# A change to a kernel

A Trainium2 kernel in raw Bass. Each change is traced through the code before it is run; then its result is given, and at the end why.

## The inputs

The reference program's inputs, by name, type and shape:

~~~text
x: float32 [4, 512, 256]
ctx_1024: float32 [4, 512, 256]
g_xattn: float32 [1]
g_ffn: float32 [1]
L0_xattn_Wq: float32 [16, 256, 16]
L0_xattn_bq: float32 [16, 16]
L0_xattn_Wk: float32 [16, 256, 16]
L0_xattn_bk: float32 [16, 16]
L0_xattn_Wv: float32 [16, 256, 16]
L0_xattn_bv: float32 [16, 16]
L0_xattn_Wo: float32 [256, 256]
L0_xattn_bo: float32 [256]
L0_ffn_gate_kernel: float32 [256, 8]
L0_ffn_w0_kernel: float32 [8, 256, 512]
L0_ffn_w1_kernel: float32 [8, 256, 512]
L0_ffn_wo_kernel: float32 [8, 512, 256]
~~~

## The kernel

This version passes the check below. Parts that the changes do not touch are left out, as marked.

~~~python
import concourse.bass as bass
from concourse import mybir
from contextlib import ExitStack
F32 = mybir.dt.float32
F16 = mybir.dt.float16
I32 = mybir.dt.int32
U32 = mybir.dt.uint32
ALU = mybir.AluOpType
ACT = mybir.ActivationFunctionType
AX_X = mybir.AxisListType.X
# ... lines 11 to 16 stand in the diff
    B, _, S = ctxT.shape
    KD = D // P
    TT = S // P
    TILES = TOKENS // P
    H = 16
    DH = D // H
    G = 4
    NG = H // G
    VW = DH + 1
    KS_ROWS = 3 * DH
    SLOTS = NG * TT
    _, NE = gate.shape
    HID = w0.shape[2]
    KH = HID // P
    REGION = TOKENS
    NT = (2 * TOKENS + NE * (P - 1)) // P
    SPARE = (NE - 1) * REGION + NT * P
    SCORE_SCALE = 1.0 / (float(DH) ** 0.5 * WSCALE * WSCALE)
    with ExitStack() as ctx:
        def sb(name, shape, dt):
            return ctx.enter_context(nc.sbuf_tensor(name, shape, dt))
        def psum(name, shape, dt=F32):
            return ctx.enter_context(nc.psum_tensor(name, shape, dt))
        def sem(name):
            return ctx.enter_context(nc.semaphore(name))
        ident = sb("ident", [P, P], F32)
        WE = sb("WE", [P, NE, 6, KD * HID], F16)
        last_expert = WE[:, NE - 1, :, :].rearrange("p a n -> p (a n)")
        X = sb("X", [P, TILES, D], F32)
        stage = sb("stage", [P, 4, KD, D], F32)
        wh = sb("wh", [P, 4, KD, D], F16)
        wl = sb("wl", [P, 4, KD, D], F16)
        bq_s = sb("bq_s", [P, 2, 2], F32)
        bv_b = sb("bv_b", [P, D], F32)
        bo_b = sb("bo_b", [P, D], F32)
# ... lines 52 to 54 left out
        st6 = sb("st6", [P, TILES, 6], F32)
        mv = sb("mv", [P, TILES, 2], F32)
        sd = sb("sd", [P, TILES], F32)
        nw = sb("nw", [P, 2, TILES], F32)
        rstd = sb("rstd", [P, TILES], F32)
        xn = sb("xn", [P, TT, D], F32)
        xth = sb("xth", [P, KD, S], F16)
        xtl = sb("xtl", [P, KD, S], F16)
        c32 = sb("c32", [P, KD, S], F32)
        cth = last_expert[:, 4096:5120].rearrange("p (k s) -> p k s", k=KD)
        ctl = last_expert[:, 5120:6144].rearrange("p (k s) -> p k s", k=KD)
# ... lines 66 to 80 stand in the diff
        earlier = sb("earlier", [P, P], F16)
        ones = sb("ones", [P, P], F16)
        iota_e = sb("iota_e", [P, NE], F32)
        iota_t = sb("iota_t", [1, NT], F32)
        entry = sb("entry", [P, TILES, 2, 2], I32)
        weight = entry[:, :, :, 1].bitcast(F32)
        lg = sb("lg", [P, TT, NE], F32)
        m8 = sb("m8", [P, TT, 8], F32)
        i8 = sb("i8", [P, TT, 8], U32)
        idf = sb("idf", [P, TT, 2], F32)
        pick = sb("pick", [P, 2, TILES, NE], F32)
        both = sb("both", [P, TT, NE], F16)
# ... lines 93 to 97 left out
        chosen = sb("chosen", [P, TT, NE], F32)
        slot = sb("slot", [P, 2, TILES], I32)
        cnt = sb("cnt", [P, NE], F32)
        cnt_i = sb("cnt_i", [P, 2, NE], I32)
        ntile = sb("ntile", [P, NE], F32)
# ... lines 103 to 114 stand in the diff
        ysb = Ef[:, 2560:3072].rearrange("p (b n) -> p b n", b=2)
# ... lines 116 to 121 stand in the diff
        rows_d = nc.dram_tensor("rows_by_token", (TOKENS + P, D), F32, kind="Internal").ap()
        slot_d = nc.dram_tensor("entry_by_slot", (SPARE, 2), I32, kind="Internal").ap()
        SC = psum("SC", [P, 2, 2, S])
        PV = psum("PV", [P, S])
        NB = 3
        WB = psum("WB", [P, NB, 512])
        HB = SC
        TX, TM, YB = WB[:, 0, :], WB[:, 1, :], (WB[:, 2, :], PV)
# ... lines 130 to 137 left out
        s_vone = sem("value_ones_set")
        s_wh = sem("weight_high_parts_made")
        s_wl = sem("weight_low_parts_made")
# ... lines 141 to 145 left out
        s_xn = sem("rows_normalised")
        s_xbo = sem("output_bias_added")
        s_fill = sem("work_bank_filled")
        s_free = sem("work_bank_emptied")
        s_dve = sem("vector_step_done")
        s_pool = sem("pool_step_done")
        s_stack = [sem(f"group{g}_stacked") for g in range(NG)]
# ... lines 153 to 158 stand in the diff
        s_gate = sem("router_weights_loaded")
        s_gsplit = sem("router_weights_split")
        s_slotno = sem("slot_numbers_made")
        s_const = sem("router_constants_made")
        s_zero = sem("token_table_cleared")
# ... lines 164 to 170 left out
        s_xn2 = sem("expert_input_normalised")
        s_share = sem("choices_weighed")
        s_slot = sem("slots_numbered")
        s_idput = sem("tokens_placed")
# ... lines 175 to 197 left out
        slot_units = {s: [] for s in range(-1, B * SLOTS + 12)}
        def place(s, *unit):
            slot_units[s].append(unit)
        for b in range(B):
            base = SLOTS * (b - 1)
            at = (lambda o: -1) if b == 0 else (lambda o: base + o)
            if b == 0:
                for c in range(2):
                    place(-1, "k", b, c)
            for k in range(KD):
                place(at(0 + k), "xt", b, k)
            for c in range(2):
                if b:
                    place(at(2 + c), "k", b, c)
                place(at(2 + c), "q", b, c)
            for h in range(2):
                place(at(4 + h), "v", b, h)
        early = {(0, 0): (-1, -1), (0, 1): (0, 2), (0, 2): (2, 5), (0, 3): (5, 8)}
        for b in range(B):
            for g in range(NG):
                home = SLOTS * b + 4 * g
                first, last = early.get((b, g), (home - 10, home - 7))
                for n in range(TT * G):
                    place(first + (last - first + 1) * n // (TT * G), "max", b, g, n // G, n % G)
                place(last, "mt", b, g)
                place(home + 5, "ot", b, g)
# ... lines 224 to 236 stand in the diff
            eng.wait_ge(s_free, number[unit] + 1)
        def part_slot(n):
            return 3 * n + 1
        def context_slot(b):
            return SLOTS * (b - 2) + 7
# ... lines 242 to 247 left out
        def _(sp):
            xr = x.rearrange("(t p) d -> p t d", p=P)
            sp.dma_start(X[:, 0:TT, :], xr[:, 0:TT, :]).then_inc(s_x0, 16)
# ... lines 251 to 256 left out
            sp.dma_start(X[:, TT:TILES, :], xr[:, TT:TILES, :]).then_inc(s_x, 16)
            for t, v in ((bv_b, bv), (bo_b, bo)):
                sp.dma_start(t[:, :], v.rearrange("(a n) -> a n", a=1).broadcast_to([P, D])).then_inc(s_small, 16)
            sp.dma_start(g32[:, :, :], gate.rearrange("(k p) n -> p k n", p=P)).then_inc(s_gate, 16)
            for n, v in enumerate((g_xattn, g_ffn)):
                sp.dma_start(gains[:, n:n + 1], v.rearrange("(a n) -> a n", a=1).broadcast_to([P, 1])).then_inc(s_small, 16)
            def stack(b, g):
                if b:
                    sp.wait_ge(s_score, 2 * (SLOTS * (b - 1) + TT * (g + 1)))
                if g == 0:
                    emptied(sp, "q", b, 1)
                for r in range(2):
                    i = 2 * g + r
                    for t, (dst, parts) in enumerate(((QS, (0, 0, 1)), (KS, (0, 1, 0)))):
                        for o, hl in enumerate(parts):
                            row = 64 * r + DH * o
                            sp.dma_start(dst[row:row + DH, 2 * g:2 * g + 2, :],
                                         nat[DH * i:DH * i + DH, t, hl, :, :]).then_inc(s_stack[g], 16)
# ... lines 275 to 280 left out
            def store_rows(b, g):
                sp.wait_ge(s_xn2, b + 1)
                sp.dma_start(rows_d[0:TOKENS, :].rearrange("(t p) d -> p t d", p=P)[:, TT * b:TT * (b + 1), :],
                             xn[:, :, :]).then_inc(s_rows, 16)
            def clear(b, g):
                sp.wait_ge(s_empty, 1)
                sp.wait_ge(s_const, 1)
                sp.dma_start(slot_d.rearrange("(p n) a -> p n a", p=P), empty).then_inc(s_zero, 16)
                sp.dma_start(rows_d[TOKENS:TOKENS + P, :], nil).then_inc(s_zero, 16)
                sp.dma_start(out[TOKENS:TOKENS + P, :], nil).then_inc(s_zero, 16)
            def store_base(b, g):
                emptied(sp, "wo", b, 1)
                sp.dma_start(out[0:TOKENS, :].rearrange("(t p) d -> p t d", p=P)[:, TT * b:TT * (b + 1), :],
# ... lines 294 to 301 stand in the diff
                    jobs.append((early.get((b, g), (0, home - 7))[1], 1, maxima, b, g))
            for _, _, job, b, g in sorted(jobs, key=lambda j: (j[0], j[1], j[3], j[4])):
                job(b, g)
            def load_entries(i, lane):
                at = sp.value_load(tile_s[0:1, bass.ds(i, 1)], min_val=0, max_val=SPARE - P)
                if since(i, NL):
                    sp.wait_ge(s_ids[lane], (i - lane) * (16 // NL))
                sp.dma_start(filled[:, bass.ds(i, 1), :], slot_d[bass.ds(at, P), :].rearrange(
                    "p (a c) -> p a c", a=1)).then_inc(s_ids[lane], 16)
            sp.wait_ge(s_idput, 16 * 2 * TILES)
# ... lines 312 to 314 left out
            whole = NT // NL * NL
# ... lines 316 to 318 left out
            for i in range(whole, NT):
                load_entries(i, i % NL)
            sp.wait_ge(s_base, 16 * B)
            sp.wait_ge(s_add, 16 * NT)
        @block.gpsimd
        def _(pool):
            steps = [0]
            def step(ins):
                steps[0] += 1
                ins.then_inc(s_pool, 1)
                pool.wait_ge(s_pool, steps[0])
            pool.dma_start(c32[:, :, :], ctxT[0].rearrange("(k p) s -> p k s", p=P)).then_inc(s_ctx, 16)
            step(nc.gpsimd.memset(ident[:, :], 0.0))
            nc.gpsimd.affine_select(out=ident[:, :], in_=ident[:, :], compare_op=ALU.not_equal, fill=1.0,
                                    base=0, pattern=[[-1, P]], channel_multiplier=1).then_inc(s_ident, 1)
            pool.wait_ge(s_ident, 1)
            nc.gpsimd.memset(KS[32:64, :, :], -MSCALE).then_inc(s_vone, 1)
# ... lines 336 to 343 stand in the diff
            def constants():
                step(nc.gpsimd.memset(ones[:, :], 1.0))
                step(nc.gpsimd.memset(earlier[:, :], 1.0))
                step(nc.gpsimd.affine_select(out=earlier[:, :], in_=earlier[:, :], compare_op=ALU.is_gt, fill=0.0,
# ... lines 348 to 350 left out
                step(nc.gpsimd.iota(iota_t[:, :], pattern=[[1, NT]], base=0, channel_multiplier=0,
# ... lines 352 to 354 left out
                nc.gpsimd.iota(entry[:, :, :, 0], pattern=[[P, TILES], [0, 2]], base=0,
                               channel_multiplier=1).then_inc(s_const, 1)
            def load_part(n):
                e, m = divmod(n, 3)
                src = (w0, w1, wo)[m][e]
                pool.dma_start(part_stage(n).rearrange("p (k n) -> p k n", n=src.shape[1]),
                               src.rearrange("(k p) n -> p k n", p=P)).then_inc(s_we[n % 2], 16)
            def low_part(n):
                e, m = divmod(n, 3)
                if n == 0:
                    pool.wait_ge(s_wl, 2)
                    load_part(0)
                    load_part(1)
                pool.wait_ge(s_w16, n + 1)
                nc.gpsimd.tensor_tensor(WE[:, e, 2 * m + 1, :], part_stage(n), WE[:, e, 2 * m, :],
                                        ALU.subtract).then_inc(s_wsplit, 1)
                pool.wait_ge(s_wsplit, n + 1)
                load_part(n + 2)
            def low_context(b):
                pool.wait_ge(s_cth, b + 1)
                nc.gpsimd.tensor_tensor(ctl[:, :, :], c32[:, :, :], cth[:, :, :], ALU.subtract).then_inc(s_ctsplit, 1)
                if b + 1 < B:
                    pool.wait_ge(s_ctsplit, b + 1)
                    pool.dma_start(c32[:, :, :], ctxT[b + 1].rearrange("(k p) s -> p k s", p=P)).then_inc(s_ctx, 16)
            def output_bias(b):
                pool.wait_ge(s_xn, b + 1)
                if b == 0:
                    pool.wait_ge(s_bias, 1)
# ... lines 383 to 410 stand in the diff
                    pool.wait_ge(s_tx, i - 1)
                pool.indirect_dma_start(xg[:, i % 2, :], None, rows_d[:, :], bass.IndirectOffsetOnAxis(
                    filled[:, i, 0:1].bitcast(U32), 0)).then_inc(s_xg[i % 2], 16)
            def scatter(i):
# ... lines 415 to 417 left out
                pool.indirect_dma_start(out[:, :], bass.IndirectOffsetOnAxis(filled[:, i, 0:1].bitcast(U32), 0),
                                        ysb[:, i % 2, :], None, compute_op=ALU.add).then_inc(s_add, 16)
            pool.wait_ge(s_rows, 16 * B)
            pool.wait_ge(s_base, 16 * B)
            pool.wait_ge(s_pv, B * SLOTS)
            LAG = 6
            for i in range(NT + LAG):
                if i < NT:
# ... lines 426 to 429 left out
        def _(act):
            def copy_output(act, q):
# ... lines 432 to 434 left out
                nc.scalar.activation(OT[:, q % 2, :], PV[:, :], ACT.Copy).then_inc(s_ot, 1)
# ... lines 436 to 438 left out
            def choice_exp(b):
                act.wait_ge(s_gap, b + 1)
                nc.scalar.activation(egap[:, :], gap[:, :], ACT.Exp).then_inc(s_egap, 1)
            def high_context(b):
                act.wait_ge(s_ctx, 16 * (b + 1))
                if b:
                    emptied(act, "v", b - 1, 1)
                nc.scalar.activation(cth[:, :, :], c32[:, :, :], ACT.Copy).then_inc(s_cth, 1)
            def high_part(n):
# ... lines 448 to 453 stand in the diff
            nc.scalar.activation(wh[:, 0:2, :, :], stage[:, 0:2, :, :], ACT.Copy, scale=WSCALE).then_inc(s_wh, 1)
            high_context(0)
            for n, (lo, hi) in enumerate(((0, TT), (TT, TILES))):
                act.wait_ge(s_stats, n + 1)
                nc.scalar.activation(sd[:, lo:hi], nw[:, 0, lo:hi], ACT.Sqrt).then_inc(s_sqrt, 1)
                if n == 0:
                    act.wait_ge(s_w2, 16 * 2)
                    nc.scalar.activation(wh[:, 2:4, :, :], stage[:, 2:4, :, :], ACT.Copy, scale=WSCALE).then_inc(s_wh, 1)
# ... lines 462 to 464 left out
            act.wait_ge(s_zero, 16 * 3)
            parts = {part_slot(n): n for n in range(3 * (NE - 1))}
            contexts = {context_slot(b): b for b in range(2, B)}
            for n in range(2 * B * SLOTS):
# ... lines 469 to 486 stand in the diff
                act.wait_ge(s_we[(3 * NE - 3 + n) % 2], 16 * ((3 * NE - 3 + n) // 2 + 1))
                if n == 0:
                    emptied(act, "v", B - 1, 1)
                nc.scalar.activation(WE[:, NE - 1, 2 * n, :], part_stage(3 * NE - 3 + n), ACT.Copy,
                                     scale=WSCALE).then_inc(s_last_high, 1)
            second_norm(B - 1)
            choice_exp(B - 1)
            def hidden(i, par):
# ... lines 495 to 497 left out
                nc.scalar.activation(silu[:, par, :], HB[:, par, 0, :], ACT.Silu, scale=1.0 / WSCALE).then_inc(s_silu, 1)
            def output(i, par):
# ... lines 500 to 502 left out
                nc.scalar.activation(ysb[:, par, :], YB[par][:, 0:D], ACT.Copy,
                                     scale=filled[:, bass.ds(i, 1), 1].bitcast(F32)).then_inc(s_ysb, 1)
            def expert_step(i, par):
                if not (isinstance(i, int) and i >= NT):
# ... lines 507 to 511 left out
            with act.Fori(4, NT - 1, 2) as i:
                for o in range(2):
                    expert_step(i + o, o)
            for i in range(NT - 1, NT + 2):
                expert_step(i, i % 2)
        @block.vector
        def _(dve):
            steps = [0]
            def step(ins):
                steps[0] += 1
                ins.then_inc(s_dve, 1)
                dve.wait_ge(s_dve, steps[0])
            def stats(lo, hi, ready):
                for t in range(lo, hi):
                    last = nc.vector.bn_stats(st6[:, t, :], X[:, t, :])
                step(last)
                for t in range(lo, hi):
                    last = nc.vector.bn_aggr(mv[:, t, :], st6[:, t, :])
                step(last)
                nc.vector.tensor_scalar(nw[:, 0, lo:hi], mv[:, lo:hi, 1], EPS, None, ALU.add).then_inc(ready, 1)
            def inverse_deviation(lo, hi, s_root, n):
                dve.wait_ge(s_root, n)
                v, a, r = nw[:, 0, lo:hi], nw[:, 1, lo:hi], rstd[:, lo:hi]
                step(nc.vector.reciprocal(r, sd[:, lo:hi]))
                step(nc.vector.tensor_tensor(a, r, r, ALU.mult))
# ... lines 537 to 543 stand in the diff
                else:
                    if b:
                        dve.wait_ge(s_fill, number["xt", b - 1, 1] + 1)
                    stored = b - 2
                if stored > 0:
# ... lines 549 to 556 stand in the diff
                return WB[:, n % NB, :]
            def split(high, low, src):
                step(nc.vector.tensor_copy(high, src))
                return nc.vector.tensor_tensor(low, src, high, ALU.subtract)
            def low_weights(n):
                dve.wait_ge(s_wh, n + 1)
                two = slice(2 * n, 2 * n + 2)
                nc.vector.scalar_tensor_tensor(out=wl[:, two, :, :].rearrange("p a k n -> p (a k n)"),
                                               in0=stage[:, two, :, :].rearrange("p a k n -> p (a k n)"), scalar=WSCALE,
                                               in1=wh[:, two, :, :].rearrange("p a k n -> p (a k n)"),
                                               op0=ALU.mult, op1=ALU.subtract).then_inc(s_wl, 1)
            def last_low(n):
                dve.wait_ge(s_last_high, n + 1)
# ... lines 570 to 575 stand in the diff
                    dve.wait_ge(s_slot, b)
                first = nc.vector.tensor_scalar(lg[:, :, :].rearrange("p t e -> p (t e)"), src[:, 0:TT * NE],
                                                1.0 / WSCALE, None, ALU.mult)
                step(first)
                for t in range(TT):
                    last = nc.vector.max(m8[:, t, :], lg[:, t, :])
                step(last)
                nc.vector.tensor_tensor(gap[:, :], m8[:, :, 1], m8[:, :, 0], ALU.subtract).then_inc(s_gap, 1)
# ... lines 584 to 587 left out
                for k in range(2):
                    last = nc.vector.tensor_tensor(
                        pick[:, k, TT * b:TT * (b + 1), :], iota_e[:, :].rearrange("p (a e) -> p a e", a=1).broadcast_to([P, TT, NE]),
                        idf[:, :, k:k + 1].broadcast_to([P, TT, NE]), ALU.is_equal)
                step(last)
                return nc.vector.tensor_tensor(both[:, :, :], pick[:, 0, TT * b:TT * (b + 1), :],
                                               pick[:, 1, TT * b:TT * (b + 1), :], ALU.add)
            def weigh_choices(b):
                dve.wait_ge(s_egap, b + 1)
                step(nc.vector.tensor_scalar(den[:, :], egap[:, :], 1.0, None, ALU.add))
                step(nc.vector.reciprocal(den[:, :], den[:, :]))
                step(nc.vector.tensor_scalar(weight[:, TT * b:TT * (b + 1), 0], den[:, :], tg[:, 1:2],
                                             1.0 / (WSCALE * WSCALE), ALU.mult, ALU.mult))
                nc.vector.tensor_tensor(weight[:, TT * b:TT * (b + 1), 1], weight[:, TT * b:TT * (b + 1), 0],
                                        egap[:, :], ALU.mult).then_inc(s_share, 1)
            def number_slots(b, src):
                ranks = src[:, 0:TT * NE].rearrange("p (t e) -> p t e", t=TT)
                step(nc.vector.tensor_tensor(slot_of[:, :, :], ranks, next_slot[:, :].rearrange(
                    "p (a e) -> p a e", a=1).broadcast_to([P, TT, NE]), ALU.add))
                for k in range(2):
                    step(nc.vector.tensor_tensor(chosen[:, :, :], slot_of[:, :, :],
                                                 pick[:, k, TT * b:TT * (b + 1), :], ALU.mult))
                    step(nc.vector.reduce_sum(slots_f[:, k, TT * b:TT * (b + 1)], chosen[:, :, :], AX_X))
                nc.vector.tensor_copy(slot[:, :, TT * b:TT * (b + 1)], slots_f[:, :, TT * b:TT * (b + 1)]).then_inc(s_slot, 1)
                dve.wait_ge(s_slot, b + 1)
                return nc.vector.tensor_tensor(next_slot[:, :], src[:, TT * NE:TT * NE + NE], next_slot[:, :], ALU.add)
            def list_tiles():
                emptied(dve, "rank", B - 1)
                one = slice(0, 1)
                step(nc.vector.scalar_tensor_tensor(out=cnt[:, :], in0=iota_e[:, :], scalar=-float(REGION),
                                                    in1=next_slot[:, :], op0=ALU.mult, op1=ALU.add))
                step(nc.vector.tensor_scalar(cnt_i[:, 0, :], cnt[:, :], float(P - 1), None, ALU.add))
# ... lines 620 to 624 left out
                while reach < NE:
                    a, z = cum[:, side, :], cum[:, 1 - side, :]
                    nc.vector.tensor_copy(z[:, 0:reach], a[:, 0:reach])
                    step(nc.vector.tensor_tensor(z[:, reach:NE], a[:, reach:NE], a[:, 0:NE - reach], ALU.add))
                    side, reach = 1 - side, 2 * reach
                wide = [1, NT, NE - 1]
                step(nc.vector.tensor_tensor(
                    before[:, 0, :, :], cum[one, side, 0:NE - 1].rearrange("p (a e) -> p a e", a=1).broadcast_to(wide),
                    iota_t[:, :].rearrange("p (t a) -> p t a", a=1).broadcast_to(wide), ALU.is_le))
                step(nc.vector.tensor_tensor(
                    before[:, 1, :, :], before[:, 0, :, :],
                    ntile[one, 0:NE - 1].rearrange("p (a e) -> p a e", a=1).broadcast_to(wide), ALU.mult))
                step(nc.vector.reduce_sum(tile_f[:, 0:2, :], before[:, :, :, :], AX_X))
                nc.vector.tensor_copy(tile_e[:, :], tile_f[:, 0, :])
                step(nc.vector.tensor_tensor(tile_f[:, 2, :], iota_t[:, :], tile_f[:, 1, :], ALU.subtract))
                step(nc.vector.tensor_scalar(tile_f[:, 2, :], tile_f[:, 2, :], float(P), None, ALU.mult))
                nc.vector.scalar_tensor_tensor(out=tile_s[:, :], in0=tile_f[:, 0, :], scalar=float(REGION),
                                               in1=tile_f[:, 2, :], op0=ALU.mult, op1=ALU.add).then_inc(s_tiles, 1)
            nc.vector.memset(PV[:, :], 0.0).then_inc(s_pz, 1)
# ... lines 644 to 646 left out
            step(nc.vector.tensor_scalar(bq_s[:, :, :], bq_s[:, :, :], WSCALE, None, ALU.mult))
            low_weights(0)
            inverse_deviation(0, TT, s_sqrt, 1)
            normalise(0, s_xn)
# ... lines 651 to 655 left out
            step(nc.vector.tensor_scalar(tg16[:, :], tg[:, :], 1.0 / WSCALE, None, ALU.mult))
            nc.vector.tensor_scalar(bo_b[:, :], bo_b[:, :], tg[:, 0:1], None, ALU.mult).then_inc(s_bias, 1)
            dve.wait_ge(s_gate, 16)
            step(nc.vector.tensor_scalar(gh[:, :, :], g32[:, :, :], WSCALE, None, ALU.mult))
            nc.vector.scalar_tensor_tensor(out=gl[:, :, :].rearrange("p k n -> p (k n)"),
# ... lines 661 to 671 stand in the diff
                    inverse_deviation(TT, TILES, s_sqrt, 2)
                if b == B - 1 and (kind, u[-1]) in (("at", 0), ("wo", 0), ("xt2", 0)):
# ... lines 674 to 682 stand in the diff
                    t, c = "qk".index(kind), u[2]
                    if b and t == 1 and c == 0:
                        for g in range(NG):
                            dve.wait_ge(s_stack[g], 16 * 12 * b)
                    high, low = nat[:, t, 0, c, :], nat[:, t, 1, c, :]
                    step(nc.vector.tensor_scalar(high, src, bq_s[:, t, c:c + 1], None, ALU.add))
                    last = nc.vector.scalar_tensor_tensor(out=low, in0=src, scalar=bq_s[:, t, c:c + 1], in1=high,
# ... lines 690 to 703 stand in the diff
                                                src, AX_X)
                elif kind == "mt":
                    g = u[2]
                    if b:
                        dve.wait_ge(s_mrow[g], 32 * b)
                    last = nc.vector.tensor_scalar(mrow[:, g, :], WB[0:G, n % NB, :], 1.0 / MSCALE, None, ALU.mult)
                elif kind == "ot":
                    g = u[2]
                    o = src.rearrange("p (t j w) -> p t j w", t=TT, j=G)
                    if b and g == 0:
                        dve.wait_ge(s_fill, number["at", b - 1, 1] + 1)
                    if b or g:
                        emptied(dve, "ot", b - (g == 0), (g - 1) % NG)
                    step(nc.vector.reciprocal(rec[:, :, :], o[:, :, :, DH]))
                    last = nc.vector.tensor_tensor(
                        att[:, :, G * DH * g:G * DH * (g + 1)].rearrange("p t (j d) -> p t j d", j=G),
                        o[:, :, :, 0:DH],
                        rec[:, :, :].rearrange("p t (j a) -> p t j a", a=1).broadcast_to([P, TT, G, DH]), ALU.mult)
                elif kind == "at":
                    last = split(ath[:, u[2], :], atl[:, u[2], :], src)
                elif kind == "wo":
                    if u[2] == 0:
                        dve.wait_ge(s_xbo, b + 1)
                    rows = X[:, TT * b + 2 * u[2]:TT * b + 2 * u[2] + 2, :].rearrange("p t d -> p (t d)")
                    last = nc.vector.scalar_tensor_tensor(out=rows, in0=src, scalar=tg16[:, 0:1], in1=rows,
                                                          op0=ALU.mult, op1=ALU.add)
                elif kind == "xt2":
                    last = split(ath[:, u[2], :], atl[:, u[2], :], src)
                elif kind == "gate":
                    last = choose(b, src, n)
                elif kind == "rank":
                    weigh_choices(b)
                    last = number_slots(b, src)
                last.then_inc(s_free, 1)
                if kind == "wo" and u[2] == 1:
                    dve.wait_ge(s_free, n + 1)
                    stats(TT * b, TT * (b + 1), s_stats2)
            list_tiles()
            def tile_split(i, par):
# ... lines 743 to 745 left out
                nc.vector.tensor_copy(xs[:, par, 0, :], TX[:, 0:D]).then_inc(s_xhigh, 1)
                dve.wait_ge(s_xhigh, i + 1)
                nc.vector.tensor_tensor(xs[:, par, 1, :], TX[:, 0:D], xs[:, par, 0, :], ALU.subtract).then_inc(s_xs, 1)
            def middle(i, par):
# ... lines 750 to 752 left out
                nc.vector.tensor_tensor(mid[:, par, :], HB[:, par, 1, :], silu[:, par, :], ALU.mult).then_inc(s_mid, 1)
            def middle_split(i, par):
# ... lines 755 to 759 left out
                nc.vector.tensor_tensor(ms[:, par, 1, :], TM, ms[:, par, 0, :], ALU.subtract).then_inc(s_ms, 1)
# ... lines 761 to 776 left out
        def _(pe):
# ... lines 778 to 782 left out
            def unit(u):
# ... lines 784 to 786 left out
                kind, b = u[0], u[1]
                if n >= NB:
                    pe.wait_ge(s_free, n - NB + 1)
                dst = WB[:, n % NB, :]
                if kind == "xt":
                    pe.wait_ge(s_xn, b + 1)
                    for t in range(TT):
                        last = nc.tensor.transpose(dst[:, P * t:P * (t + 1)], xn[:, t, P * u[2]:P * (u[2] + 1)], ident[:, :])
                elif kind in "qk":
# ... lines 796 to 800 left out
                    if b == 0:
                        pe.wait_ge(s_wh, 1)
                        pe.wait_ge(s_wl, 1)
# ... lines 804 to 807 left out
                elif kind == "v":
                    if b == 0:
                        pe.wait_ge(s_wh, 2)
                        pe.wait_ge(s_wl, 2)
# ... lines 812 to 816 left out
                elif kind == "max":
                    _, _, g, tt, j = u
# ... lines 819 to 821 left out
                    last = nc.tensor.matmul(dst, QS[64 * r:64 * r + KS_ROWS, pair, P * tt:P * (tt + 1)],
                                            KS[64 * r:64 * r + KS_ROWS, pair, :], start=True, stop=True)
                elif kind == "mt":
                    g = u[2]
                    emptied(pe, "max", b, g, TT - 1, G - 1)
                    for t in range(TT):
                        last = nc.tensor.transpose(dst[0:G, P * t:P * (t + 1)], mx[:, g % 2, t, :], ident[:, :])
                elif kind == "ot":
# ... lines 830 to 833 left out
                elif kind == "at":
# ... lines 835 to 837 left out
                elif kind == "wo":
                    emptied(pe, "at", b, 1)
                    for tt in range(2):
                        tok = slice(P * (2 * u[2] + tt), P * (2 * u[2] + tt + 1))
                        for k in range(KD):
                            last = three(dst[:, D * tt:D * (tt + 1)], ath[:, k, tok], atl[:, k, tok],
                                         wh[:, 3, k, :], wl[:, 3, k, :], k == 0, k == KD - 1)
                elif kind == "xt2":
                    pe.wait_ge(s_xn2, b + 1)
                    for t in range(TT):
                        last = nc.tensor.transpose(dst[:, P * t:P * (t + 1)], xn[:, t, P * u[2]:P * (u[2] + 1)], ident[:, :])
                elif kind == "gate":
                    emptied(pe, "xt2", b, 1)
                    if b == 0:
                        pe.wait_ge(s_gsplit, 1)
                    for t in range(TT):
                        for k in range(KD):
                            last = three(dst[:, NE * t:NE * (t + 1)], ath[:, k, P * t:P * (t + 1)],
                                         atl[:, k, P * t:P * (t + 1)], gh[:, k, :], gl[:, k, :], k == 0, k == KD - 1)
                elif kind == "rank":
                    emptied(pe, "gate", b)
# ... lines 859 to 865 left out
            def scores(n):
                s, pp = divmod(n, 2)
                b, s = divmod(s, SLOTS)
                g, st = divmod(s, TT)
                if (st, pp) == (0, 0):
                    pe.wait_ge(s_mrow[g], 32 * (b + 1))
                if n >= 2:
                    pe.wait_ge(s_exp, n - 1)
                for r in range(2):
                    rows = slice(64 * r, 64 * r + KS_ROWS + 1)
                    last = nc.tensor.matmul(SC[:, n % 2, r, :], KS[rows, 2 * g + pp, P * st:P * (st + 1)],
                                            QS[rows, 2 * g + pp, :], start=True, stop=True)
                last.then_inc(s_score, 1)
# ... lines 879 to 895 stand in the diff
            scores(0)
            scores(1)
            for s in range(B * SLOTS):
# ... lines 899 to 911 stand in the diff
            def turn_tile(i, par):
                pe.wait_ge(s_xg[par], i * 8 - 8 * par + 16)
                if since(i, 1):
                    pe.wait_ge(s_xs, i)
                for k in range(KD):
                    last = nc.tensor.transpose(TX[:, P * k:P * (k + 1)], xg[:, par, P * k:P * (k + 1)], ident[:, :])
                last.then_inc(s_tx, 1)
            def hidden(i, par, e):
# ... lines 920 to 922 left out
                for k in range(KD):
                    xh, xl = (xs[:, par, h, P * k:P * (k + 1)] for h in range(2))
                    for m in range(2):
                        high, low = (WE[:, bass.ds(e, 1), 2 * m + h, HID * k:HID * (k + 1)].rearrange(
                            "p a n -> p (a n)") for h in range(2))
                        last = three(HB[:, par, m, :], xh, xl, high, low, k == 0, k == KD - 1)
# ... lines 929 to 936 left out
            def output(i, par, e):
# ... lines 938 to 940 left out
                for k in range(KH):
                    mh, ml = (ms[:, par, h, P * k:P * (k + 1)] for h in range(2))
                    high, low = (WE[:, bass.ds(e, 1), 4 + h, D * k:D * (k + 1)].rearrange(
                        "p a n -> p (a n)") for h in range(2))
                    last = three(YB[par][:, 0:D], mh, ml, high, low, k == 0, k == KH - 1)
                last.then_inc(s_y, 1)
            def expert(i):
                return pe.value_load(tile_e[0:1, bass.ds(i, 1)], min_val=0, max_val=NE - 1)
# ... lines 949 to 951 left out
            def expert_step(i, par):
                if not (isinstance(i, int) and i >= NT):
                    hidden(i, par, expert(i))
                if not (isinstance(i, int) and i >= NT - 1):
                    turn_tile(i + 1, 1 - par)
                if since(i, 1) and not (isinstance(i, int) and i > NT):
# ... lines 958 to 963 left out
            with pe.Fori(4, NT - 1, 2) as i:
                for o in range(2):
                    expert_step(i + o, o)
            for i in range(NT - 1, NT + 2):
                expert_step(i, i % 2)
_NAMES = ["x", "ctxT", "g_xattn", "g_ffn", "wq", "bq", "wk", "bk", "wv", "bv", "woT", "bo", "gate", "w0", "w1", "wo"]
def kernel(x, ctx_1024, g_xattn, g_ffn, L0_xattn_Wq, L0_xattn_bq, L0_xattn_Wk, L0_xattn_bk, L0_xattn_Wv, L0_xattn_bv,
# ... lines 971 to 977 left out
    B, S, D = x.shape
    H, _, DH = L0_xattn_Wq.shape
# ... lines 980 to 1002 left out
~~~

## The check

Each version is built for the chip and then run in the instruction-level simulator with its race detector on. The run must end, and the outputs must be finite and agree with the reference within bounds. A version can fail by a data race, a semaphore race, a deadlock, NaN or inf, wrong values, a read of memory that it has not written, or a refusal by the build. The simulator fills memory that was never written with NaN and refuses most reads of bytes that still belong to an earlier tile.

## Change 1, to the kernel above

~~~diff
--- before.py
+++ after.py
@@ -11,6 +11,8 @@
 P = 128
 EPS = 1e-5
 WSCALE = 16.0
+EVEN_AT, ODD_AT = 0.5, 1.0
+EXP_BIAS = 8 * 0.6931471805599453
 MSCALE = 256.0
 def program(nc, x, ctxT, g_xattn, g_ffn, wq, bq, wk, bk, wv, bv, woT, bo, gate, w0, w1, wo, out):
     TOKENS, D = x.shape
@@ -66,15 +68,16 @@
         nat = sb("nat", [P, 2, 2, 2, S], F16)
         QS = last_expert[:, 0:4096].rearrange("p (h s) -> p h s", h=H // 2)
         KS = sb("KS", [P, H // 2, S], F16)
-        V = sb("V", [P, 2, TT, H, VW], F32)
+        V = sb("V", [P, 2, 2, TT, H, VW], F16)
+        v32 = xn[:, :, :].rearrange("p (h t) d -> p h (t d)", h=2)
         mx = sb("mx", [P, 2, TT, G], F32)
         mrow = sb("mrow", [G, NG, S], F16)
-        E = sb("E", [P, 4, 2, S], F32)
+        E = sb("E", [P, 2, 2, S], F32)
+        EP = sb("EP", [P, 4, 2, 2, S], F16)
         OT = sb("OT", [P, 2, S], F32)
         rec = sb("rec", [P, TT, G], F32)
         att = sb("att", [P, TT, D], F32)
-        ath = sb("ath", [P, KD, S], F16)
-        atl = sb("atl", [P, KD, S], F16)
+        ath, atl = xth, xtl
         g32 = sb("g32", [P, KD, NE], F32)
         gh = sb("gh", [P, KD, NE], F16)
         gl = sb("gl", [P, KD, NE], F16)
@@ -103,12 +106,11 @@
         cum = sb("cum", [P, 2, NE], F32)
         attf = att[:, :, :].rearrange("p t d -> p (t d)")
         before = attf[0:1, 0:2 * NT * (NE - 1)].rearrange("p (a t e) -> p a t e", a=2, t=NT)
-        tile_f = sb("tile_f", [1, 3, NT], F32)
+        tile_f = attf[0:1, 2 * NT * (NE - 1):2 * NT * (NE - 1) + 3 * NT].rearrange("p (a t) -> p a t", a=3)
         tile_e = sb("tile_e", [1, NT], I32)
         tile_s = sb("tile_s", [1, NT], I32)
         slots_f = sb("slots_f", [P, 2, TILES], F32)
-        filled = sb("filled", [P, NT, 2], I32)
-        Ef = E[:, :, :, :].rearrange("p a b n -> p (a b n)")
+        Ef = EP[:, :, :, :, :].rearrange("p a h b n -> p (a h b n)").bitcast(F32)
         xg = Ef[:, 0:512].rearrange("p (b d) -> p b d", b=2)
         silu = Ef[:, 512:1536].rearrange("p (b n) -> p b n", b=2)
         mid = Ef[:, 1536:2560].rearrange("p (b n) -> p b n", b=2)
@@ -116,6 +118,7 @@
         natf = nat[:, :, :, :, :].rearrange("p a b c n -> p (a b c n)")
         xs = natf[:, 0:1024].rearrange("p (b h n) -> p b h n", b=2, h=2)
         ms = natf[:, 1024:3072].rearrange("p (b h n) -> p b h n", b=2, h=2)
+        filled = Ef[:, 3072:3072 + 2 * NT].bitcast(I32).rearrange("p (t a) -> p t a", a=2)
         empty = Ef[:, 0:2 * (SPARE // P)].bitcast(I32).rearrange("p (n a) -> p n a", a=2)
         slot_no = Ef[:, 512:512 + SPARE // P].bitcast(I32)
         nil = Ef[:, 1024:1024 + D]
@@ -153,6 +156,8 @@
         s_mrow = [sem(f"group{g}_maxima_placed") for g in range(NG)]
         s_score = sem("scores_done")
         s_exp = sem("exponentials_done")
+        s_even = sem("even_heads_exponentials_split")
+        s_odd = sem("odd_heads_exponentials_split")
         s_pv = sem("values_weighted")
         s_ot = sem("attention_output_copied")
         s_pz = sem("output_bank_zeroed")
@@ -224,13 +229,13 @@
         for b in range(B):
             end = SLOTS * (b + 1)
             for c in range(2):
-                place(end + 2, "at", b, c)
+                place(end + 4, "at", b, c)
             for h in range(2):
-                place(end + 3, "wo", b, h)
+                place(end + 5, "wo", b, h)
             for k in range(KD):
-                place(end + 5, "xt2", b, k)
-            place(end + 6, "gate", b)
-            place(end + 8, "rank", b)
+                place(end + 7, "xt2", b, k)
+            place(end + 8, "gate", b)
+            place(end + 10, "rank", b)
         order = [u for s in sorted(slot_units) for u in slot_units[s]]
         number = {u: n for n, u in enumerate(order)}
         def emptied(eng, *unit):
@@ -294,8 +299,8 @@
                              X[:, TT * b:TT * (b + 1), :]).then_inc(s_base, 16)
             jobs = [(-2, 3, clear, 0, 0)]
             for b in range(B):
-                jobs.append((SLOTS * (b + 1) + 5, 2, store_rows, b, 0))
-                jobs.append((SLOTS * (b + 1) + 6, 3, store_base, b, 0))
+                jobs.append((SLOTS * (b + 1) + 7, 2, store_rows, b, 0))
+                jobs.append((SLOTS * (b + 1) + 8, 3, store_base, b, 0))
                 for g in range(NG):
                     home = SLOTS * b + 4 * g
                     jobs.append((home - 12 if b else -2, 0, stack, b, g))
@@ -336,8 +341,10 @@
             pool.wait_ge(s_vone, 1)
             nc.gpsimd.memset(KS[96:128, :, :], -MSCALE).then_inc(s_vone, 1)
             pool.wait_ge(s_vone, 2)
-            nc.gpsimd.memset(V[:, :, :, :, :], 1.0).then_inc(s_vone, 1)
+            nc.gpsimd.memset(V[:, :, 0, :, :, :], WSCALE).then_inc(s_vone, 1)
             pool.wait_ge(s_vone, 3)
+            nc.gpsimd.memset(V[:, :, 1, :, :, :], 0.0).then_inc(s_vone, 1)
+            pool.wait_ge(s_vone, 4)
             step(nc.gpsimd.memset(nil, 0.0))
             step(nc.gpsimd.memset(empty, 0))
             nc.gpsimd.iota(slot_no, pattern=[[1, SPARE // P]], base=0, channel_multiplier=SPARE // P).then_inc(s_slotno, 1)
@@ -383,28 +390,35 @@
                 rows = X[:, TT * b:TT * (b + 1), :]
                 nc.gpsimd.tensor_tensor(rows, rows, bo_b[:, :].rearrange("p (a d) -> p a d", a=1).broadcast_to([P, TT, D]),
                                         ALU.add).then_inc(s_xbo, 1)
-            def place_entries(b):
-                pool.wait_ge(s_slot, b + 1)
-                if b == 0:
+            def place_entries(t):
+                pool.wait_ge(s_slot, t // TT + 1)
+                if t == 0:
                     pool.wait_ge(s_zero, 16 * 3)
-                for t in range(TT * b, TT * (b + 1)):
-                    for k in range(2):
-                        pool.indirect_dma_start(slot_d[:, :], bass.IndirectOffsetOnAxis(slot[:, k, t:t + 1].bitcast(U32), 0),
-                                                entry[:, t, k, :], None).then_inc(s_idput, 16)
+                for k in range(2):
+                    pool.indirect_dma_start(slot_d[:, :], bass.IndirectOffsetOnAxis(slot[:, k, t:t + 1].bitcast(U32), 0),
+                                            entry[:, t, k, :], None).then_inc(s_idput, 16)
+            def split_odd(n):
+                pool.wait_ge(s_exp, n + 1)
+                nc.gpsimd.tensor_tensor(EP[:, n % 4, 1, 1, :], E[:, n % 2, 1, :], EP[:, n % 4, 0, 1, :],
+                                        ALU.subtract).then_inc(s_odd, 1)
             low_context(0)
             constants()
-            jobs = [(part_slot(n), 0, low_part, n) for n in range(3 * (NE - 1))]
+            jobs = [(part_slot(n) + 1, 0, low_part, n) for n in range(3 * (NE - 1))]
+            for n in range(2 * B * SLOTS):
+                jobs.append((n / 2, -1, split_odd, n))
             for b in range(B):
                 if b:
                     jobs.append((context_slot(b), 1, low_context, b))
                 jobs.append((SLOTS * (b - 1) + 3, 2, output_bias, b))
                 if b < B - 1:
-                    jobs.append((SLOTS * (b + 1) + 9, 3, place_entries, b))
+                    for t in range(TT):
+                        jobs.append((SLOTS * (b + 1) + 11 + t, 3, place_entries, TT * b + t))
             for _, _, job, arg in sorted(jobs, key=lambda j: j[0:2]):
                 job(arg)
             pool.wait_ge(s_last_low, 1)
             load_part(3 * NE - 1)
-            place_entries(B - 1)
+            for t in range(TILES - TT, TILES):
+                place_entries(t)
             def gather(i):
                 pool.wait_ge(s_ids[i % NL], 16 * (i // NL + 1))
                 if i >= 2:
@@ -448,6 +462,7 @@
                 e, m = divmod(n, 3)
                 act.wait_ge(s_we[n % 2], 16 * (n // 2 + 1))
                 nc.scalar.activation(WE[:, e, 2 * m, :], part_stage(n), ACT.Copy, scale=WSCALE).then_inc(s_whigh, 1)
+            def scaled_part(n):
                 act.wait_ge(s_whigh, n + 1)
                 nc.scalar.activation(part_stage(n), part_stage(n), ACT.Copy, scale=WSCALE).then_inc(s_w16, 1)
             act.wait_ge(s_w, 16 * 2)
@@ -469,18 +484,25 @@
                 act.wait_ge(s_score, n + 1)
                 if n >= 4:
                     act.wait_ge(s_pv, (n - 4) // 2 + 1)
-                nc.scalar.activation(E[:, n % 4, :, :], SC[:, n % 2, :, :], ACT.Exp,
+                if n >= 2:
+                    act.wait_ge(s_even, n - 1)
+                    act.wait_ge(s_odd, n - 1)
+                nc.scalar.activation(E[:, n % 2, :, :], SC[:, n % 2, :, :], ACT.Exp, bias=EXP_BIAS,
+                                     scale=SCORE_SCALE)
+                nc.scalar.activation(EP[:, n % 4, 0, :, :], SC[:, n % 2, :, :], ACT.Exp, bias=EXP_BIAS,
                                      scale=SCORE_SCALE).then_inc(s_exp, 1)
                 s, half = divmod(n, 2)
-                if half == 1 and s % TT == 0 and s:
+                if half == 0 and s % TT == 1 and s > 1:
                     copy_output(act, s // TT - 1)
+                if half == 0 and s - 1 in parts:
+                    scaled_part(parts[s - 1])
                 if half == 1 and s in contexts:
                     high_context(contexts[s])
                 if half == 1 and s in parts:
                     high_part(parts[s])
-                if half == 1 and s >= SLOTS and s % SLOTS == 4:
+                if half == 1 and s >= SLOTS and s % SLOTS == 6:
                     second_norm(s // SLOTS - 1)
-                if half == 1 and s >= SLOTS and s % SLOTS == 7:
+                if half == 1 and s >= SLOTS and s % SLOTS == 9:
                     choice_exp(s // SLOTS - 1)
             copy_output(act, B * NG - 1)
             for n in range(3):
@@ -537,7 +559,9 @@
                 step(nc.vector.tensor_tensor(a, a, v, ALU.mult))
                 step(nc.vector.tensor_scalar(a, a, -0.5, 1.5, ALU.mult, ALU.add))
                 step(nc.vector.tensor_tensor(r, r, a, ALU.mult))
-            def normalise(b, ready):
+            def normalise(b, ready, n=0):
+                if n:
+                    dve.wait_ge(s_free, n)
                 if ready is s_xn2:
                     dve.wait_ge(s_fill, number["xt", min(b + 2, B - 1), 1] + 1)
                     stored = b
@@ -549,8 +573,8 @@
                     dve.wait_ge(s_fill, number["xt2", stored - 1, 1] + 1)
                     dve.wait_ge(s_rows, 16 * stored)
                 for t in range(TT):
-                    n = TT * b + t
-                    last = nc.vector.tensor_scalar(xn[:, t, :], X[:, n, :], mv[:, n, 0:1], rstd[:, n:n + 1],
+                    at = TT * b + t
+                    last = nc.vector.tensor_scalar(xn[:, t, :], X[:, at, :], mv[:, at, 0:1], rstd[:, at:at + 1],
                                                    ALU.subtract, ALU.mult)
                 last.then_inc(ready, 1)
             def bank(n):
@@ -570,6 +594,10 @@
                 nc.vector.scalar_tensor_tensor(out=WE[:, NE - 1, 2 * n + 1, :], in0=part_stage(3 * NE - 3 + n),
                                                scalar=WSCALE, in1=WE[:, NE - 1, 2 * n, :],
                                                op0=ALU.mult, op1=ALU.subtract).then_inc(s_last_low, 1)
+            def split_even(n):
+                dve.wait_ge(s_exp, n + 1)
+                nc.vector.tensor_tensor(EP[:, n % 4, 1, 0, :], E[:, n % 2, 0, :], EP[:, n % 4, 0, 0, :],
+                                        ALU.subtract).then_inc(s_even, 1)
             def choose(b, src, n):
                 if b:
                     dve.wait_ge(s_share, b)
@@ -661,11 +689,21 @@
                                            in0=g32[:, :, :].rearrange("p k n -> p (k n)"), scalar=WSCALE,
                                            in1=gh[:, :, :].rearrange("p k n -> p (k n)"),
                                            op0=ALU.mult, op1=ALU.subtract).then_inc(s_gsplit, 1)
+            step(nc.vector.tensor_scalar(bv_b[:, :], bv_b[:, :], WSCALE, None, ALU.mult))
             dve.wait_ge(s_const, 1)
+            exp_splits = {}
+            for s in range(B * SLOTS):
+                units = slot_units[s]
+                half = len(units) // 2
+                for m, k in ((2 * s, EVEN_AT * half), (2 * s + 1, half + ODD_AT * (len(units) - half))):
+                    n = len([u for q in slot_units for u in slot_units[q] if q < s]) + int(k)
+                    exp_splits.setdefault(n, []).append(m)
             for n, u in enumerate(order):
+                for m in exp_splits.get(n, []):
+                    split_even(m)
                 kind, b = u[0], u[1]
                 if kind == "xt" and u[2] == 0 and b:
-                    normalise(b, s_xn)
+                    normalise(b, s_xn, n)
                 if kind == "max" and u[2:] == (0, 0, 0) and b == 0:
                     dve.wait_ge(s_x, 16)
                     stats(TT, TILES, s_stats)
@@ -674,9 +712,11 @@
                     last_low(("at", "wo", "xt2").index(kind))
                 if kind == "xt2" and u[2] == 0:
                     inverse_deviation(TT * b, TT * (b + 1), s_sqrt2, b + 1)
-                    normalise(b, s_xn2)
+                    normalise(b, s_xn2, n)
                 dve.wait_ge(s_fill, n + 1)
                 src = bank(n)
+                if kind in ("xt", "at", "xt2") and n:
+                    dve.wait_ge(s_free, n)
                 if kind == "xt":
                     last = split(xth[:, u[2], :], xtl[:, u[2], :], src)
                 elif kind in "qk":
@@ -690,14 +730,15 @@
                                                           op0=ALU.add, op1=ALU.subtract)
                 elif kind == "v":
                     if b == 0:
-                        dve.wait_ge(s_vone, 3)
+                        dve.wait_ge(s_vone, 4)
                     if b >= 2 and u[2] == 0:
                         dve.wait_ge(s_pv, SLOTS * (b - 1))
-                    for tt in range(2):
-                        last = nc.vector.scalar_tensor_tensor(
-                            out=V[:, b % 2, 2 * u[2] + tt, :, 0:DH],
-                            in0=src[:, D * tt:D * (tt + 1)].rearrange("p (h d) -> p h d", h=H), scalar=1.0 / WSCALE,
-                            in1=bv_b[:, :].rearrange("p (h d) -> p h d", h=H), op0=ALU.mult, op1=ALU.add)
+                    step(nc.vector.tensor_tensor(v32[:, u[2], :].rearrange("p (t d) -> p t d", t=2),
+                                                 src.rearrange("p (t d) -> p t d", t=2),
+                                                 bv_b[:, :].rearrange("p (a d) -> p a d", a=1).broadcast_to([P, 2, D]), ALU.add))
+                    high, low = (V[:, b % 2, h, 2 * u[2]:2 * u[2] + 2, :, 0:DH].rearrange("p t h d -> p (t h) d")
+                                 for h in range(2))
+                    last = split(high, low, v32[:, u[2], :].rearrange("p (h d) -> p h d", d=DH))
                 elif kind == "max":
                     _, _, g, tt, j = u
                     last = nc.vector.reduce_max(mx[:, g % 2, tt, (j % 2) * 2 + j // 2:(j % 2) * 2 + j // 2 + 1],
@@ -879,17 +920,20 @@
             def weigh(s):
                 b, q = divmod(s, SLOTS)
                 g, st = divmod(q, TT)
-                pe.wait_ge(s_exp, 2 * s + 2)
+                pe.wait_ge(s_even, 2 * s + 2)
+                pe.wait_ge(s_odd, 2 * s + 2)
                 if st == 0 and s:
                     pe.wait_ge(s_ot, s // TT)
                 if st == 0 and g == 0:
                     emptied(pe, "v", b, 1)
-                for j in range(G):
-                    last = nc.tensor.matmul(PV[32 * j:32 * j + VW, :], V[:, b % 2, st, G * g + j, :],
-                                            E[:, (2 * s + j // 2) % 4, j % 2, :], start=(st == 0), stop=(st == TT - 1))
+                for hv, he in ((0, 0), (0, 1), (1, 0)):
+                    for j in range(G):
+                        last = nc.tensor.matmul(PV[32 * j:32 * j + VW, :], V[:, b % 2, hv, st, G * g + j, :],
+                                                EP[:, (2 * s + j // 2) % 4, he, j % 2, :],
+                                                start=(st == 0 and hv == he), stop=(st == TT - 1 and hv == 1))
                 last.then_inc(s_pv, 1)
             pe.wait_ge(s_ident, 1)
-            pe.wait_ge(s_vone, 3)
+            pe.wait_ge(s_vone, 4)
             pe.wait_ge(s_pz, 1)
             for u in slot_units[-1]:
                 unit(u)
@@ -899,13 +943,15 @@
                 units = slot_units[s]
                 for u in units[:len(units) // 2]:
                     unit(u)
+                if s:
+                    weigh(s - 1)
                 if s + 1 < B * SLOTS:
                     scores(2 * s + 2)
                 for u in units[len(units) // 2:]:
                     unit(u)
                 if s + 1 < B * SLOTS:
                     scores(2 * s + 3)
-                weigh(s)
+            weigh(B * SLOTS - 1)
             for s in range(B * SLOTS, B * SLOTS + 12):
                 for u in slot_units[s]:
                     unit(u)
~~~

### Trace

1. Hunks in order.
- Constants EVEN_AT, ODD_AT and EXP_BIAS (about 5.545).
- Buffers: V becomes fp16 high/low, v32 aliases xn, E shrinks to 2 slots, EP (fp16, 4 slots) is new, ath/atl alias xth/xtl.
- tile_f moves into att; Ef is now a view of EP; filled sits at Ef[3072:3072+2*NT].
- Semaphores s_even and s_odd.
- Units at, wo, xt2, gate and rank move two slots later; SP jobs store_rows and store_base follow.
- Pool: V memsets (s_vone reaches 4), place_entries per tile, split_odd jobs, low_part key moved from part_slot(n) to part_slot(n)+1.
- ACT: high_part split into high_part and scaled_part; two Exp per score step; copy_output, second_norm and choice_exp later.
- DVE: normalise takes n, split_even, bv_b scaled, exp_splits, new v unit.
- PE: weigh uses three products per head and runs one slot later.

2. Space. The index ranges give D=256, KD=2, HID=512, S=512. Taking NE=8 and B=4, NT=39. E goes 16384 to 8192, EP adds 16384, ath/atl free 4096, filled frees 312, tile_f frees 468, V stays 8704. Growth is 16384-8192-4096-312-468 = 3316 bytes. Summing the printed tensors: WE 98304, X 16384, EP 16384, stage/nat/KS/E 8192 each, V 8704, wh/wl/xn/c32/mrow/OT/att 4096 each, xth+xtl 4096, and about 3.6 KB of small ones: 98304+16384+16384+32768+8704+28672+4096 = 205312, plus bv_b/bo_b 2048, ident 512, pick 1024 and about 3.4 KB more, near 212.3 KB. The Trainium skill's SBUF page puts the usable size near 208 KiB = 212992. Several tensors stand in lines left out, so the total is tight and cannot be finished; it stays a risk.

3. Ef aliases. ysb ends at 3072, filled takes 3072:3150 of 4096. The first load_entries comes after `sp.wait_ge(s_idput, 16 * 2 * TILES)`; that needs the last rank (slot 16B+10), which PE fills after `weigh(B * SLOTS - 1)`. So EP is no longer read. tile_f in att ends at 546+117=663 of 1024. Closed.

4. xth as ath. In window m, xt fills at slots 16m and 16m+1, q at +2 and +3, at (batch m-1) at +4, wo +5, xt2 +7, gate +8. DVE writes only after `dve.wait_ge(s_fill, n + 1)`, and the PE program has issued the earlier readers first; the TensorE page says matmuls complete in program order. Closed.

5. v32 as xn. v is at slots +4 and +5, after xt's transposes (s_fill order) and before xn2's normalise at +7, which waits `s_free, n`. The store of an older xn2 is covered by the s_rows wait in normalise for that batch. Closed. bv_b is scaled by 16 and src carries 16; the ones column is 16 too, so the ratio holds.

6. PV groups. `start=(st == 0 and hv == he)` is true only for (0,0), so each 32-partition quadrant clears once per group; the PSUM page makes zero regions per bank and quadrant. Both operands are fp16. Exp peaks near 256, inside fp16. Closed.

7. ACT operands. `bias=EXP_BIAS` is a nonzero float. The ScalarE page allows an immediate bias; how the builder lowers it is not printed. E[n%2] is reused after s_even and s_odd reach n-1, which is split(n-2); EP[n%4] after s_pv. Values and races close.

8. Does the one-slot-later weigh block copy_output? copy_output(0) runs after exp(10); it needs weigh(3), issued in PE slot 4 before scores(10). weigh(4) in slot 5 then finds s_ot=1. No cycle here. On DVE, split_even(2s+1) at the end of slot s needs scores(2s+1), issued at the end of slot s-1. No cycle here either.

9. Is the Pool queue order compatible with ACT's? `part_slot(n)` returns 3n+1, so part_slot(0)=1. Jobs are `(part_slot(n) + 1, 0, low_part, n)` and `(n / 2, -1, split_odd, n)`, sorted on the first two fields. Head of the list: output_bias(0) at -13, split_odd(0) at 0, split_odd(1) at 0.5, split_odd(2) at 1, split_odd(3) at 1.5, split_odd(4) at (2.0,-1), then low_part(0) at (2,0). So split_odd(4) precedes low_part(0).

10. Who starts the first weight load? In low_part: `if n == 0: pool.wait_ge(s_wl, 2); load_part(0); load_part(1)`. The other calls are `load_part(n + 2)`, later, and `load_part(3 * NE - 1)` after all jobs. The printed Pool body before the jobs calls only `low_context(0)` and `constants()`. The increment of s_we[0] thus first comes from low_part(0).

11. Who needs it? The ACT loop at n=3 has s=1, half=1, and `parts = {part_slot(n): n ...}` maps 1 to 0. After exp(3) it calls high_part(0), whose first instruction is `act.wait_ge(s_we[n % 2], 16 * (n // 2 + 1))`, i.e. s_we[0] >= 16.

12. Running both by hand. ACT has issued exp(0) to exp(3), so s_exp stops at 4. ACT holds at s_we[0] >= 16. Pool finishes split_odd(0..3), then split_odd(4) executes `pool.wait_ge(s_exp, n + 1)`, s_exp >= 5. The fifth increment is exp(4), behind ACT's wait. Pool's load_part(0) is behind split_odd(4). Each waits for the other on every schedule.

13. Would moving scaled_part explain the new key safely? It puts w16 for part 0 after exp(4) at s=2, matching low_part's `s_w16` wait at key 2. That match covers the subtraction only; the two initial loads are inside the same function and slid past the split that needs exp(4). Before the change, Pool had no split_odd and reached them freely. The suspicion does not close.

14. Remaining places. For n>=1 the load of part n+2 is issued in low_part(n) at key 3n+2 and needed at slot 3n+7, so only the start is broken. place_entries at 16(b+1)+11+t follows rank at +10. SP keys track the moved units.

15. Weighing. The ACT/Pool cycle at s_we[0] and s_exp is certain once the kernel runs. Ahead of it stand only two unproved build risks, the tight SBUF total and the float bias. The forecast is a deadlock around the fifth exponential, with ACT in high_part(0) and Pool in split_odd(4).

Verdict before the run: it deadlocks (chance of passing: 3 in 100).

### Result

The version deadlocked.

~~~text
DeadlockException: Deadlock detected!
simulate(): machine quiescent with 25 timeline(s) still parked — deadlock:
  core 0 I-123: parked on SemWait { wait: SyncWait { sync_type: semaphore, id: 119, ant_name: Some("work_bank_emptied"), wait_mode: sem_ge_imm, wait_value: Some(46), wait_reg: None }, receive_overhead_ns: 0 }
  core 0 I-1509: parked on SemWait { wait: SyncWait { sync_type: semaphore, id: 154, ant_name: Some("expert_weights_loaded0"), wait_mode: sem_ge_imm, wait_value: Some(16), wait_reg: None }, receive_overhead_ns: 8 }
  core 0 I-2712: parked on SemWait { wait: SyncWait { sync_type: semaphore, id: 131, ant_name: Some("exponentials_done"), wait_mode: sem_ge_imm, wait_value: Some(5), wait_reg: None }, receive_overhead_ns: 7 }
[cut]
~~~

## Trying a fix

Steps 9 to 12 found it. I-1509 is the scalar wait, expert_weights_loaded0 at 16; I-2712 wants exponentials_done 5, matching split_odd(4), split_even(4) or scores(6). I-123's 46 fits unit ("mt", 0, 1), number 45; the rest is cut. A repair must issue both first loads before the split jobs.

~~~diff
--- before.py
+++ after.py
@@ -369,8 +369,4 @@
             def low_part(n):
                 e, m = divmod(n, 3)
-                if n == 0:
-                    pool.wait_ge(s_wl, 2)
-                    load_part(0)
-                    load_part(1)
                 pool.wait_ge(s_w16, n + 1)
                 nc.gpsimd.tensor_tensor(WE[:, e, 2 * m + 1, :], part_stage(n), WE[:, e, 2 * m, :],
@@ -404,4 +400,7 @@
             low_context(0)
             constants()
+            pool.wait_ge(s_wl, 2)
+            load_part(0)
+            load_part(1)
             jobs = [(part_slot(n) + 1, 0, low_part, n) for n in range(3 * (NE - 1))]
             for n in range(2 * B * SLOTS):
~~~

Both loads now precede every split, behind the same s_wl wait, so high_part(0) can pass and exp(4) can follow. The s_wl increments likely depend on no later Pool job, since low_weights(1) is likely in the left-out vector prologue. No count or space total changes. The failing run had already got past the build. The remaining risk is a race or value fault in the many new aliases, hidden until now by the early stop. Chance of passing: 77 in 100.

The patched version passed the check.

The pass confirms that the moved loads end the deadlock, with the split jobs and the later `low_part` key kept; the patched version was not run on a chip. The patch cures the fault. `output_bias(0)` and `low_context(1)` now stand behind the `s_wl` wait. "must issue both first loads before the split jobs" is too strict: `load_part(0)` has to precede `split_odd(4)`, `load_part(1)` only `split_odd(10)`. The place of `low_weights(1)` was guessed.

## Why change 1 failed

The deciding rule comes from the code: each engine runs its own program in order, so a load queued behind a wait is not issued until that wait is met, and the two engines deadlock when the increment that meets it comes only after the other engine's wait for the load. In the passing kernel the block inside `low_part(0)` was safe, because Pool had no split job ahead of it. A chip would hang too (not run), since both waits are real semaphore waits.

The trace in hindsight. The forecast was right, and steps 9 to 12 decided it.

Step 9 is false in "Head of the list: output_bias(0) at -13, split_odd(0) at 0": `context_slot(1)` is 16 * (1 - 2) + 7 = -9, so `low_context(1)` stands between them. The cycle is unaffected.

The failing run shows that the program was built, which settles step 2's space doubt and step 7's question about the float bias; the patched version keeps both. Step 2 rested on assumed B and NE and on tensors left out. Step 8 used the `s_pv` wait of `copy_output`, which is left out.

To carry over. When a job that also issues start-up loads gets a later key in a sorted per-engine queue, and new waiting jobs join that queue, list what now precedes the loads and check that none of their waits needs an increment that another engine makes only after its own wait for those loads.
